# A change to a kernel

A Trainium2 kernel in raw Bass. Each change is traced through the code before it is run; then its result is given, and at the end why.

## The inputs

From the reference program:

~~~python
kernel_name = 'mk_seq_postln_d1_jaxref_r4_d74a36'
~~~

The reference program's inputs, by name, type and shape:

~~~text
L0_attn_x: float32 [4, 2048, 256]
L0_attn_W1q: float32 [256, 256]
L0_attn_b1q: float32 [256]
L0_attn_W2q: float32 [256, 256]
L0_attn_b2q: float32 [256]
L0_attn_W1k: float32 [256, 256]
L0_attn_b1k: float32 [256]
L0_attn_W2k: float32 [256, 256]
L0_attn_b2k: float32 [256]
L0_attn_W1v: float32 [256, 256]
L0_attn_b1v: float32 [256]
L0_attn_W2v: float32 [256, 256]
L0_attn_b2v: float32 [256]
L0_attn_ln_w: float32 [256]
L0_attn_ln_b: float32 [256]
L0_ffn_ln_gamma: float32 [256]
L0_ffn_ln_beta: float32 [256]
L0_ffn_mu: float32 [256, 16, 16]
L0_ffn_scale: float32 [1]
L0_ffn_w1: float32 [16, 256, 64]
L0_ffn_b1: float32 [16, 64]
L0_ffn_w2: float32 [16, 64, 256]
L0_ffn_b2: float32 [16, 256]
~~~

## The kernel

This version passes the check below. Parts that the changes do not touch are left out, as marked.

~~~python
from contextlib import ExitStack
import concourse.bass as bass
from concourse import mybir
F32 = mybir.dt.float32
F32R = mybir.dt.float32r
ALU = mybir.AluOpType
ACT = mybir.ActivationFunctionType
P = 128
GT = 4
LN_EPS = 1e-5
NORM_EPS = 1e-12
BANK = 512
QUAD, FOUR = 32, 4
def build(nc, x, xT, W1q, b1q, W2qT_b, W1k, b1k, W2kT_b, W1v, b1v, W2v, b2v, ln_w, ln_b,
          gamma, beta, mu, scale, w1, b1, w2, b2, out):
    B, T, D = x.shape
# ... lines 17 to 19 left out
    KB = D // P
    SB = ES // P
    TILES = B * T // P
    GROUPS = TILES // GT
    GB = GROUPS // B
# ... lines 25 to 30 left out
    out_t = out.rearrange("b (t p) d -> p (b t) d", p=P)
    top = ExitStack()
    with top:
# ... lines 34 to 38 left out
        with nc.sbuf_tensor("ET_hi", [P, GROUPS, SB * GT, P], F32R) as place:
            ET_hi = place
        x1_all = sb("x1_all", [P, TILES, D])
# ... lines 42 to 50 left out
        xn = [xn_all[:, q * GT * (D + 1):(q + 1) * GT * (D + 1)].rearrange("p (t d) -> p t d", t=GT)
# ... lines 52 to 86 left out
        PAIRS = E // 2
# ... lines 88 to 109 left out
        def take_statistics(dve, a, r):
            dve.wait_ge(chunk_done, GT * a + 2 * r + 2)
            nc.vector.bn_stats(st_o[:, r, :], out_pair(r).rearrange("p t d -> p d t")).then_inc(o_stats, 1)
        def take_deviation(dve, a, r):
            dve.wait_ge(o_stats, 2 * a + r + 1)
            nc.vector.tensor_scalar(ve_o[:, 2 * r:2 * r + 2],
                                    st_o[:, r, :].rearrange("p (t s) -> p t s", s=3)[:, :, 2],
                                    1.0 / D, LN_EPS * SCORE_DIV2, ALU.mult, ALU.add).then_inc(o_ve, 1)
        def weight_out(a, c):
            mean = st_o[:, c // 2, 3 * (c % 2) + 1:3 * (c % 2) + 2]
            nc.vector.scalar_tensor_tensor(out=out_tile(c), in0=out_tile(c), scalar=mean, in1=lnw_rows[:, :],
                                           op0=ALU.subtract, op1=ALU.mult).then_inc(o_weighted, 1)
        def add_out(dve, a, c):
# ... lines 123 to 127 left out
            nc.vector.scalar_tensor_tensor(out=z, in0=out_tile(c), scalar=rs_o[:, c:c + 1], in1=z,
                                           op0=ALU.mult, op1=ALU.add).then_inc(z_ready, 1)
# ... lines 130 to 135 left out
        def invert_o(pool, a, r):
            pool.wait_ge(o_ve, 2 * a + r + 1)
            pair = slice(2 * r, 2 * r + 2)
            pool.tensor_tensor(rs_o[:, pair], ve_o[:, pair], minus_half[:, pair], ALU.pow).then_inc(o_rs, 1)
        def pair_moments(st):
            return st.rearrange("p r (t s) -> p (r t) s", s=3)
        def z_deviation(dve, a, p):
# ... lines 143 to 145 left out
            nc.vector.tensor_scalar(ve_z[:, p, :], pair_moments(st_z[:, p, :, :])[:, :, 2], 1.0 / D, LN_EPS,
                                    ALU.mult, ALU.add).then_inc(z_ve, 1)
# ... lines 148 to 152 left out
        def apply_z(act, a, p, tiles):
            act.wait_ge(z_shift, a + 1)
            for t in tiles:
                xt = x1_all[:, bass.ds(GT * a + t, 1), :].rearrange("p o d -> p (o d)")
                nc.scalar.activation(xt, xt, ACT.Identity, scale=r_z[:, p, t:t + 1],
                                     bias=nm_z[:, p, t:t + 1]).then_inc(x1_ready, 1)
# ... lines 159 to 161 left out
        def invert_x1(pool, a, p):
            pool.wait_ge(z_rs, a + 1)
            pool.tensor_tensor(vinv[:, :], r_z[:, p, :], r_z[:, p, :], ALU.mult).then_inc(z_vinv, 1)
            pool.wait_ge(z_vinv, a + 1)
            pool.tensor_tensor(var_x1[:, :], var_z[:, p, :], vinv[:, :], ALU.mult).then_inc(x1_var, 1)
            pool.wait_ge(x1_var, a + 1)
            pool.tensor_tensor(ve_x1[:, :], var_x1[:, :], eps_cols[:, :], ALU.add).then_inc(x1_ve, 1)
# ... lines 169 to 171 left out
        def scale_tokens(k, q):
            for t in range(GT):
                tile = GT * k + t
                nc.vector.scalar_tensor_tensor(
                    out=xn[q][:, t, 0:D], in0=x1_all[:, bass.ds(tile, 1), :].rearrange("p o d -> p (o d)"),
                    scalar=r2_all[:, bass.ds(tile, 1)], in1=g_rows[:, :],
                    op0=ALU.mult, op1=ALU.mult).then_inc(tok_scaled, 1)
        def add_beta(engine, k, q):
            if k == 1:
                engine.wait_ge(tok_weighted, 1)
            else:
                engine.wait_ge(tok_scaled, GT if k == 0 else GT * k)
            engine.tensor_tensor(xn[q][:, :, 0:D], xn[q][:, :, 0:D],
                               b_rows[:, :].unsqueeze(1).to_broadcast([P, GT, D]), ALU.add).then_inc(xn_ready, 1)
# ... lines 186 to 191 left out
        def floor_norms(dve, k, q):
            dve.wait_ge(n2_ready, GT * k + GT + 1)
            nc.vector.tensor_scalar(n2_low[:, q, :], n2[:, q, :], NORM_EPS ** 2, None, ALU.max
                                    ).then_inc(n2_floored, 1)
# ... lines 196 to 198 left out
        def turn_xn(pe, k, q):
# ... lines 200 to 202 left out
            for kb in range(KB):
                for t in range(GT):
                    last = nc.tensor.transpose(xnT_ps[kb][:, t * P:(t + 1) * P],
                                               xn[q][:, t, kb * P:(kb + 1) * P], ident[:, :])
            last.then_inc(xnT_done, 1)
        def round_xnT(act, k, q):
# ... lines 209 to 216 stand in the diff
        with ExitStack() as attn:
            def asb(name, shape, dt=F32):
                return sb(name, shape, dt, attn)
# ... lines 220 to 222 left out
            staged = x1_all[:, TILES - 16:TILES, :].rearrange("p t d -> p (t d)")
# ... lines 224 to 347 left out
            K_SLOT, V_SLOT = 0, 3
# ... lines 349 to 352 left out
            tail_hi = [state_hi, h_hi[:, K_SLOT, :, 0:D], h_hi[:, K_SLOT, :, D:2 * D], h_hi[:, V_SLOT, :, 0:D]]
            tail_lo = [state_lo, h_lo[:, K_SLOT, :, 0:D], h_lo[:, K_SLOT, :, D:2 * D], h_lo[:, V_SLOT, :, 0:D]]
# ... lines 355 to 368 left out
            def _(sp):
                def load_x(g):
                    sp.dma_start(x1_all[:, bass.ds(g * GT, GT), :], x_t[:, bass.ds(g * GT, GT), :]).then_inc(x_loaded, 16)
# ... lines 372 to 417 left out
            def _(pool):
# ... lines 419 to 436 left out
                def add_ln_b(g, pairs=range(2)):
# ... lines 438 to 440 left out
                    for r in pairs:
                        xp = x1_all[:, bass.ds(g * GT + 2 * r, 2), :]
                        pool.tensor_tensor(xp, xp, lnb_rows[:, :].unsqueeze(1).to_broadcast([P, 2, D]),
                                           ALU.add).then_inc(xb_ready, 1)
# ... lines 445 to 448 left out
                def split_ktok(g, m):
                    pool.wait_ge(ktok_rounded, 2 * g + m + 1)
                    pair = slice(2 * m, 2 * m + 2)
                    pool.tensor_tensor(ktok_lo[:, pair, :], k_tok[:, pair, 0:D], ktok_hi[:, pair, :].bitcast(F32),
                                       ALU.subtract).then_inc(ktok_split, 1)
                def split_v(g, m):
                    pool.wait_ge(v_rounded, 2 * g + m + 1)
                    pair = slice(2 * m, 2 * m + 2)
                    pool.tensor_tensor(v_lo[:, pair, :], v_tok[:, pair, :], v_hi[:, pair, :].bitcast(F32),
                                       ALU.subtract).then_inc(v_split, 1)
                def split_vsum(g, m):
                    pool.wait_ge(vsum_rounded, 2 * g + m + 1)
                    pair = slice(2 * m, 2 * m + 2)
# ... lines 462 to 466 left out
                def scale_mu():
                    pool.wait_ge(mu_copied, 1)
                    pool.tensor_tensor(mu_unit[:, :, :], mu_in[:, :, :],
                                       mu_rows_sb.unsqueeze(1).to_broadcast([P, KB, ES]), ALU.mult
# ... lines 471 to 475 left out
                def weight_tokens(q):
                    pool.wait_ge(tok_divided, GT)
                    pool.tensor_tensor(xn[q][:, :, 0:D], xn[q][:, :, 0:D],
                                       g_rows[:, :].unsqueeze(1).to_broadcast([P, GT, D]), ALU.mult
                                       ).then_inc(tok_weighted, 1)
# ... lines 481 to 488 stand in the diff
                        split_vsum(a, 0)
                    if attend and settle:
                        invert_z(pool, a - 1, j % 2)
                        invert_x1(pool, a - 1, j % 2)
                    if attend and not settle:
# ... lines 494 to 498 left out
                    if attend and settle:
# ... lines 500 to 530 left out
            def _(act):
# ... lines 532 to 535 left out
                def bias(n, m):
# ... lines 537 to 546 left out
                def hidden(g, j, n, m):
# ... lines 548 to 552 left out
                    nc.scalar.activation(exact, ps, ACT.Gelu, bias=bias(n, m)).then_inc(h_rounded, 1)
# ... lines 554 to 557 left out
                def round_ktok(g):
# ... lines 559 to 561 left out
                    for m in range(2):
                        pair = slice(2 * m, 2 * m + 2)
                        nc.scalar.copy(ktok_hi[:, pair, :], k_tok[:, pair, 0:D]).then_inc(ktok_rounded, 1)
                def round_vsum(g, m):
                    act.wait_ge(v_summed, GT * g + 2 * m + 1)
                    pair = slice(2 * m, 2 * m + 2)
                    nc.scalar.copy(vsum_hi[:, pair, :], v_sum[:, pair, :]).then_inc(vsum_rounded, 1)
                def round_v(g, m):
                    act.wait_ge(v_biased, 2 * g + m + 1)
                    pair = slice(2 * m, 2 * m + 2)
                    nc.scalar.copy(v_hi[:, pair, :], v_tok[:, pair, :]).then_inc(v_rounded, 1)
# ... lines 573 to 576 left out
                def round_state(ba, i, to=state_hi):
                    act.wait_ge(state_updated, CB * ba + i)
                    nc.scalar.copy(to[:, :, :], state_halves).then_inc(state_rounded, 1)
                def divide_tokens(k, q, tiles):
# ... lines 581 to 583 left out
                    for t in tiles:
                        tile = GT * k + t
                        nc.scalar.activation(xn[q][:, t, 0:D], x1_all[:, tile, :], ACT.Copy,
                                             scale=r2_all[:, tile:tile + 1]).then_inc(tok_divided, 1)
# ... lines 588 to 592 left out
                def mu_factors():
                    act.wait_ge(mu_rs, 1)
                    nc.scalar.activation(mu_fac[:, :], mu_inv[:, :], ACT.Copy, scale=scale_col[:, :]).then_inc(mu_scaled, 1)
                    act.wait_ge(mu_scaled, 1)
                    for sblk in range(SB):
                        nc.scalar.activation(mu_diag[:, sblk, :], ident[:, :], ACT.Copy,
                                             scale=mu_fac[:, sblk:sblk + 1]).then_inc(mu_spread, 1)
# ... lines 600 to 609 left out
                def body(g, j, ba, attend=True, project=True, settle=True, more=True):
# ... lines 611 to 629 left out
                    def follow(c):
                        i = GT * ja + c
                        if i + 1 < TB:
                            round_state(ba, i + 1)
# ... lines 634 to 637 left out
                    if attend and not settle:
                        mu_factors()
                        copy_mu_rows()
                    if attend:
                        round_masked(a)
# ... lines 643 to 650 stand in the diff
                    if attend:
                        round_vsum(a, 1)
                    hidden(g, j, WV1, 0)
                    if attend:
                        follow(1)
# ... lines 656 to 660 left out
                    if attend:
                        follow(2)
                        if settle and more:
# ... lines 664 to 683 left out
            def _(pe):
# ... lines 685 to 771 left out
                def scores(a, chunks):
                    if chunks[0] == 0:
                        if not (isinstance(a, int) and a == 0):
                            pe.wait_ge(masked_split, a)
                        pe.wait_ge(h_rounded, 6 * a + 4)
                    for c in chunks:
                        if c % 2 == 0:
                            pe.wait_ge(kT_moved[c // 2], 16 * FOUR * a + 16 * FOUR)
                        toks = slice(c * P, (c + 1) * P)
                        for kb in range(KB):
                            last = nc.tensor.matmul(scores_ps[:, toks], kT[:, c // 2, kb, c % 2, :], hq[:, kb, toks],
                                                    start=(kb == 0), stop=(kb == KB - 1))
                    if chunks[-1] == GT - 1:
                        last.then_inc(scores_done, 1)
                def read_state(ba, i, c, p, start, stop, hi=state_hi, lo=state_lo):
                    pe.wait_ge(state_split, CB * ba + i)
                    if c == 0:
                        pe.wait_ge(hkq_split, 4 * (GB * ba + i // GT) + 4)
                    toks = slice(c * P, (c + 1) * P)
                    for kb in range(KB):
                        last = split3(out_tile(c), (h_hi[:, p, kb, toks], h_lo[:, p, kb, toks]),
                                      (hi[:, kb, :], lo[:, kb, :]), start and kb == 0, stop and kb == KB - 1, shared=True)
                    return last
# ... lines 795 to 811 left out
                def carry(a, c, start):
                    pe.wait_ge(vsum_split, 2 * a + c // 2 + 1)
                    if isinstance(a, int) and a == 0 and c == 1:
                        pe.wait_ge(ones_rounded, 1)
                    nc.tensor.matmul(out_tile(c), ones_r[:, :], vsum_hi[:, c, :], start=start, stop=False,
                                     skip_group_check=True)
                    nc.tensor.matmul(out_tile(c), ones_r[:, :], vsum_lo[:, c, :], start=False, stop=False,
                                     skip_group_check=True)
                def chunk(a, ja, ba, c, p, updated=False):
# ... lines 821 to 831 left out
                    else:
                        attend_chunk(a, c, True, False)
                        carry(a, c, False)
                        last = read_state(ba, i, c, p, False, True)
# ... lines 836 to 838 left out
                def last_chunks(a, ja, ba, p):
                    i = GT * ja
                    def update(c):
                        pe.wait_ge(state_split, CB * ba + i + c)
                        update_state(a, c, False)
# ... lines 844 to 852 stand in the diff
                    scores(a, (0, 1))
                    update(0)
                    scores(a, (2, 3))
# ... lines 856 to 890 left out
                def body(g, j, ba, attend=True, project=True, settle=True, more=True):
# ... lines 892 to 904 left out
                    if opening:
                        scores(a, (0, 1))
                    elif attend:
                        scores(a, range(GT))
                    if not attend:
# ... lines 910 to 917 stand in the diff
                    if opening:
                        update_state(a, 0, True)
                    elif attend:
                        chunk(a, ja, ba, 0, p)
                    hidden(g, j, WV1, 0)
                    if opening:
                        chunk(a, ja, ba, 0, p, updated=True)
                    if attend:
                        chunk(a, ja, ba, 1, p)
# ... lines 927 to 945 left out
            def _(dve):
# ... lines 947 to 952 left out
                def bias(n, m):
# ... lines 954 to 972 left out
                def spread_b2k():
                    dve.wait_ge(fold_loaded, 16 * 2)
                    for kb in range(KB):
                        nc.vector.tensor_scalar(b2k_wide[:, kb, :], ones[:, :], w2k_in[:, kb, D:D + 1], None,
                                                ALU.mult).then_inc(b2k_spread, 1)
# ... lines 978 to 996 left out
                def bias_v(g, j, m):
# ... lines 998 to 1000 left out
                    nc.vector.tensor_tensor(v_tok[:, 2 * m:2 * m + 2, :],
                                            job_bank(j, V2[m])[:, :].rearrange("p (t d) -> p t d", t=2),
                                            b2v_rows[:, :].unsqueeze(1).to_broadcast([P, 2, D]),
                                            ALU.add).then_inc(v_biased, 1)
# ... lines 1005 to 1018 left out
                def close_sum(g, j):
                    if j < GB - 1:
                        dve.wait_ge(v_summed, GT * g + GT - 1)
                        dve.wait_ge(vsum_split, 2 * g + 1)
                        nc.vector.scalar_tensor_tensor(out=v_sum[:, 0, :], in0=v_tok[:, GT - 1, :],
                                                       scalar=k_tok[:, GT - 1, D:D + 1], in1=v_sum[:, GT - 1, :],
                                                       op0=ALU.mult, op1=ALU.add).then_inc(v_summed, 1)
# ... lines 1026 to 1036 left out
                def split_state(ba, i, hi=state_hi, lo=state_lo):
                    dve.wait_ge(state_rounded, CB * ba + i)
# ... lines 1039 to 1044 left out
                def exponent_shift():
                    dve.wait_ge(moe_loaded, 16 * 6)
                    nc.vector.tensor_scalar(shift[:, :], scale_col[:, :], -1.0, None, ALU.mult).then_inc(scale_neg, 1)
                    dve.wait_ge(scale_neg, 1)
                    nc.vector.tensor_tensor(shift[:, :], shift[:, :], scale_col[:, :], ALU.min).then_inc(shift_ready, 1)
                def body(g, j, ba, attend=True, project=True, settle=True, more=True):
                    a, ja = g - 1, (j - 1) % GB
                    p = ja % 2
                    def follow(c):
                        i = GT * ja + c + 1
                        if i < TB:
                            split_state(ba, i)
# ... lines 1057 to 1062 left out
                    if attend:
                        split_masked(a)
                    if attend:
                        sum_v(a, ja, 1)
# ... lines 1067 to 1077 stand in the diff
                        exponent_shift()
                    if attend:
                        if settle:
                            shift_z(dve, a - 1, 1 - p)
                        pair_statistics(dve, a, 0)
                        follow(1)
# ... lines 1084 to 1123 left out
                        z_statistics(a, p, 1)
                        z_deviation(dve, a, p)
                def last_body(a, ba):
# ... lines 1127 to 1132 stand in the diff
                    tail_state(2)
                    sum_v(a, ja, 2)
# ... lines 1135 to 1143 stand in the diff
                split_first_x()
                dve.wait_ge(masks_ready, 1)
                spread_b2k()
# ... lines 1147 to 1151 left out
                body(1, 1, 0, settle=False)
                with dve.Fori(0, B - 1) as b:
# ... lines 1154 to 1166 left out
        with ExitStack() as moe:
            def msb(name, shape, dt=F32):
                return sb(name, shape, dt, moe)
            def msem(name):
                return sem(name, moe)
            with nc.sbuf_tensor("ET_lo", [P, GROUPS, SB * GT, P], F32R) as place:
# ... lines 1173 to 1175 left out
            rinv = msb("rinv", [P, TILES])
            blank = msb("blank", [P, 12])
            with nc.sbuf_tensor("x1_over_xnT", [P, 2, GT, D], F32) as place:
# ... lines 1179 to 1183 left out
            SPLIT = (1, 2, 3)
            FIRST = GB * SPLIT[0]
            SPLIT_GROUPS = range(FIRST, GB * SPLIT[-1] + GB)
            AGAIN = 2 * GB
            x1_spill = nc.dram_tensor("x1_spill", [len(SPLIT_GROUPS), P, GT, D], F32, kind="Internal").ap()
            x1_again = [e_turn[0][:, :, :, :, :].rearrange("p f s t c -> p (f s t c)"),
# ... lines 1190 to 1193 left out
            x1_again = {FIRST + n: place.rearrange("p (t d) -> p t d", d=D) for n, place in enumerate(x1_again)}
            x1_spilled = [msem(f"x1_spilled{i}") for i in range(2)]
            x1_reloaded = [msem(f"x1_reloaded{i}") for i in range(2)]
            e_rounded = msem("e_rounded")
            e_split = msem("e_split")
            so_split = msem("so_split")
# ... lines 1200 to 1205 left out
            with nc.sbuf_tensor("so_hi", [P, B, SB, D], F32R) as place:
                so_hi = place
            w1_sb = msb("w1_sb", [P, KB, E, H])
            w1_loaded = msem("w1_loaded")
            w2_loaded = msem("w2_loaded")
            ones_set = msem("ones_set")
            logits_done = msem("logits_done")
            e_ready = msem("e_ready")
            e_turned = msem("e_turned")
            e_moved = [msem(f"e_moved{i}") for i in range(2)]
            tile_folded = msem("tile_folded")
            half_folded = msem("half_folded")
            rinv_ready = msem("rinv_ready")
            colinv_ready = msem("colinv_ready")
            slot_in_ready = msem("slot_in_ready")
            slot_in_turned = msem("slot_in_turned")
            slot_inT_ready = msem("slot_inT_ready")
# ... lines 1223 to 1228 left out
            hs_block = [hs.rearrange("p r (b e s) -> p r b e s", b=B, e=2)[w * H:(w + 1) * H, :, :, w, :]
                        for w in range(2)]
            hs_blank = [hs.rearrange("p r (b e s) -> p r b e s", b=B, e=2)[w * H:(w + 1) * H, :, :, 1 - w, :]
                        for w in range(2)]
            hs_blanked = msem("hs_blanked")
# ... lines 1234 to 1236 left out
            hs_done = msem("hs_done")
            hs_biased = msem("hs_biased")
            hs_ready = msem("hs_ready")
            soT_done = msem("soT_done")
            soT_ready = msem("soT_ready")
# ... lines 1242 to 1252 stand in the diff
            y_added = msem("y_added")
            y_stats = msem("y_stats")
# ... lines 1255 to 1266 stand in the diff
                for kb in range(KB):
                    sp.dma_start(w1_sb[:, kb, :, :], w1[:, kb * P:(kb + 1) * P, :].rearrange("e p h -> p e h")
                                 ).then_inc(w1_loaded, 16)
                def exchange_e(g):
                    sp.wait_ge(e_turned, GT * g + 2 * GT)
                    for j in range(FOUR):
                        quad = slice(QUAD * j, QUAD * j + QUAD)
# ... lines 1274 to 1276 left out
                def spill_x1(g):
# ... lines 1278 to 1281 left out
                    sp.dma_start(x1_spill[n], x1_all[:, GT * g:GT * g + GT, :]).then_inc(x1_spilled[n % 2], 16)
                def reload_x1(g):
# ... lines 1284 to 1294 left out
                    sp.dma_start(x1_again[g], x1_spill[n]).then_inc(x1_reloaded[n % 2], 16)
                for g in range(GROUPS):
                    if g + GB - 1 in SPLIT_GROUPS:
# ... lines 1298 to 1304 left out
                for g in range(FIRST, AGAIN):
                    reload_x1(g)
                for k in range(LAST):
# ... lines 1308 to 1324 stand in the diff
                    pool.wait_ge(e_rounded, g - FIRST + 1)
                    exact = ET_all[:, g, :, :]
                    pool.tensor_tensor(ET_lo[:, g, :, :], exact, ET_hi[:, g, :, :].bitcast(F32), ALU.subtract
                                       ).then_inc(e_split, 1)
                def route(b, last):
                    for q in range(GB):
# ... lines 1331 to 1335 left out
                        if not (last and q >= GB - 3):
                            add_beta(pool, GB * b + q + 3, (q + 3) % GB)
                        if GB * b + q - 2 in SPLIT_GROUPS and not (last and q == GB - 1):
                            split_e(GB * b + q - 2)
                        if b == 0 and q == 0:
                            xp = x1_all[:, GT * (GROUPS - 1) + 2:GT * GROUPS, :]
                            pool.tensor_tensor(xp, xp, lnb_rows[:, :].unsqueeze(1).to_broadcast([P, 2, D]),
                                               ALU.add).then_inc(xb_ready, 1)
# ... lines 1344 to 1353 left out
                for b in range(1, B - 1):
                    route(b, last=False)
                route(B - 1, last=True)
# ... lines 1357 to 1360 left out
                    pool.memset(hs_blank[w], 0.0).then_inc(hs_blanked, 1)
                pool.wait_ge(hs_blanked, 2)
                for g in range(GROUPS - GB + 1, GROUPS):
# ... lines 1364 to 1381 stand in the diff
                    tiles = slice(2 * pair, 2 * pair + 2)
# ... lines 1383 to 1390 stand in the diff
            def _(act):
                def exps(b, t):
                    q = t // GT % GB
# ... lines 1394 to 1396 left out
                    nc.scalar.activation(e_tok[:, t % 4, :], log_ps[t % 2][:, 0:ES], ACT.Exp, bias=shift[:, :],
                                         scale=xinv[:, q, t % GT:t % GT + 1],
# ... lines 1399 to 1441 left out
                route(B - 1, last=True)
                for half in range(2):
# ... lines 1444 to 1446 left out
                    pairs = slice(half * PAIRS // 2, (half + 1) * PAIRS // 2)
                    nc.scalar.activation(hs[:, pairs, :], hs[:, pairs, :], ACT.Gelu).then_inc(hs_ready, 1)
                round_e(GROUPS - 1)
                for n in range(4):
                    act.wait_ge(so_done, n + 1)
                    nc.scalar.copy(so_hi[:, n, :, :] if n in SPLIT else so[:, n, :, :], so_ps[n][:, :].rearrange("p (s d) -> p s d", s=SB)
# ... lines 1453 to 1483 stand in the diff
                    q = t // GT % GB
                    toks = slice((t % GT) * P, (t % GT + 1) * P)
                    if t % GT == 0:
# ... lines 1487 to 1536 left out
                for r in range(PAIRS):
                    pe.wait_ge(slot_inT_ready, SB * B + 1 + r // 4)
# ... lines 1539 to 1555 left out
                for n in range(B):
                    pe.wait_ge(soT_ready, 3 * B + n + 1)
# ... lines 1558 to 1565 left out
                for k in range(GROUPS):
                    for t in range(GT):
                        if k == 0:
                            pe.wait_ge(so_ready, t + 1)
                        if k > 1 and t < SUMMED:
                            pe.wait_ge(y_summed, SUMMED * (k - 2) + t + 1)
# ... lines 1572 to 1591 left out
            def _(dve):
# ... lines 1593 to 1641 left out
                def normalise_slots(b):
                    if b < B - 1:
                        dve.wait_ge(tile_folded, TB * b + 2 * TB)
                    for s in range(SB):
# ... lines 1646 to 1651 left out
                        nc.vector.tensor_scalar(slot_in[:, s, :], fold_ps(b)[s][:, 0:D], colinv[:, s:s + 1], None,
                                                ALU.mult).then_inc(slot_in_ready, 1)
                    nc.vector.reciprocal(rinv[:, bass.ds(TB * b, TB)], rsum[:, bass.ds(TB * b, TB)]
                                         ).then_inc(rinv_ready, 1)
# ... lines 1656 to 1669 left out
                for half in range(2):
                    dve.wait_ge(hs_done, half + 1)
                    pairs = slice(half * PAIRS // 2, (half + 1) * PAIRS // 2)
                    for w in range(2):
                        rows = slice(w * H, (w + 1) * H)
                        ps = bank[2 + half][rows, :].rearrange("p (r b e s) -> p r b e s", b=B, e=2, s=S)
                        nc.vector.tensor_tensor(hs_block[w][:, pairs, :, :], ps[:, :, :, w, :],
                                                b1T[rows, pairs].unsqueeze(2).unsqueeze(3).to_broadcast(
                                                    [H, PAIRS // 2, B, S]), ALU.add).then_inc(hs_biased, 1)
                for half in range(2):
                    for db in range(KB):
                        dve.wait_ge(soT_done, KB * half + db + 1)
                        eh = slice(half * E // 2, (half + 1) * E // 2)
                        for n in range(B):
                            nc.vector.tensor_tensor(
                                soT[:, db, n, half * P:(half + 1) * P].rearrange("p (r e s) -> p r e s", e=2, s=S),
                                bank[(4, 0)[db] + half][:, :].rearrange("p (r n e s) -> p r n e s", n=B, e=2, s=S
                                                                        )[:, :, n, :, :],
                                b2T[:, db, eh].rearrange("p (r e) -> p r e", e=2).unsqueeze(3
                                    ).to_broadcast([P, PAIRS // 2, 2, S]), ALU.add).then_inc(soT_ready, 1)
                for n in SO_ORDER:
                    dve.wait_ge(so_ready, n + 1)
# ... lines 1692 to 1768 stand in the diff
_NAMES = ["L0_attn_" + n for n in _INS[:15]] + ["L0_ffn_" + n for n in _INS[15:]]
def kernel(**inputs):
    import numpy as _np
# ... lines 1772 to 1791 left out
~~~

## The check

Each version is built for the chip and then run in the instruction-level simulator with its race detector on. The run must end, and the outputs must be finite and agree with the reference within bounds. A version can fail by a data race, a semaphore race, a deadlock, NaN or inf, wrong values, a read of memory that it has not written, or a refusal by the build. The simulator fills memory that was never written with NaN and refuses most reads of bytes that still belong to an earlier tile.

## Change 1, to the kernel above

~~~diff
--- before.py
+++ after.py
@@ -209,8 +209,8 @@
             act.wait_ge(xnT_done, k + 1)
             for kb in range(KB):
                 nc.scalar.copy(xnT_hi[q % 2][:, kb, :], xnT_ps[kb][:, :]).then_inc(xnT_rounded, 1)
-        def split_xnT(dve, k, q):
-            for kb in range(KB):
+        def split_xnT(dve, k, q, halves=range(KB)):
+            for kb in halves:
                 dve.wait_ge(xnT_rounded, KB * k + kb + 1)
                 nc.vector.tensor_tensor(xnT_lo[q % 2][:, kb, :], xnT_ps[kb][:, :],
                                         xnT_hi[q % 2][:, kb, :].bitcast(F32), ALU.subtract).then_inc(xnT_split, 1)
@@ -481,8 +481,8 @@
                 def body(g, j, ba, attend=True, project=True, settle=True, more=True):
                     a = g - 1
                     if not project:
+                        add_beta(pool, 1, 1)
                         split_vsum(a, 1)
-                        add_beta(pool, 1, 1)
                         invert_norms(pool, 0, 0, minus_half[:, :])
                         return
                     if attend:
@@ -643,8 +643,10 @@
                     else:
                         round_m()
                     hidden(g, j, WQ1, 0)
+                    if attend and not settle:
+                        follow(0)
                     hidden(g, j, WQ1, 1)
-                    if attend:
+                    if attend and settle:
                         follow(0)
                     if attend and not settle:
                         round_mu()
@@ -844,9 +846,9 @@
                     def read(c):
                         if c % 2 == 0:
                             pe.wait_ge(z_ready, GT * a + c + 2)
-                        carry(a, c, c % 2 == 0)
-                        read_state(ba, i + c, c, p, False, False, tail_hi[c], tail_lo[c])
+                        read_state(ba, i + c, c, p, c % 2 == 0, False, tail_hi[c], tail_lo[c])
                     def attend(c):
+                        carry(a, c, False)
                         attend_chunk(a, c, False, True).then_inc(chunk_done, 1)
                     pe.wait_ge(k_biased, GT * a + GT)
                     turn_xn(pe, 0, 0)
@@ -910,8 +912,8 @@
                         fold_weights()
                     hidden(g, j, WQ1, 0)
                     if opening:
+                        scores(a, (2, 3))
                         spread_mu_factors()
-                        scores(a, (2, 3))
                     hidden(g, j, WQ1, 1)
                     if opening:
                         pe.wait_ge(mu_copied, 1)
@@ -1067,11 +1069,14 @@
                         sum_v(a, ja, 2)
                     if not attend:
                         split_m()
+                    if attend and not settle:
+                        follow(0)
                     split_h(g, j, WQ1, 0)
                     if not more:
                         scale_tokens(0, 0)
                     if attend:
-                        follow(0)
+                        if settle:
+                            follow(0)
                         close_sum(a, ja)
                     split_h(g, j, WQ1, 1)
                     if not attend:
@@ -1127,6 +1132,7 @@
                     ja, p = (GB - 1), (GB - 1) % 2
                     def tail_state(c):
                         split_state(ba, GT * ja + c, tail_hi[c], tail_lo[c])
+                    floor_norms(dve, 0, 0)
                     tail_state(1)
                     mask_scores(a)
                     sum_v(a, ja, 1)
@@ -1135,9 +1141,9 @@
                     split_masked(a)
                     add_out(dve, a - 1, 2)
                     add_out(dve, a - 1, 3)
+                    split_xnT(dve, 0, 0, (0,))
                     tail_state(3)
-                    floor_norms(dve, 0, 0)
-                    split_xnT(dve, 0, 0)
+                    split_xnT(dve, 0, 0, (1,))
                     dve.wait_ge(v_split, 2 * GROUPS)
                     scale_tokens(2, 2)
                 split_weight(WK1)
@@ -1242,11 +1248,15 @@
             so_ps = [bank[n] for n in (6, 7, 2, 3)]
             so_done = msem("so_done")
             so_ready = msem("so_ready")
-            y = xn
+            y = {k: x1_again[k] if k in SPLIT_GROUPS else x1_all[:, GT * k:GT * k + GT, :] for k in range(GROUPS)}
+            scaled = [xn[q][:, GT - 1, 0:D] for q in range(GB)]
             st_y = msb("st_y", [P, 2, 2, 6])
             ve_y = msb("ve_y", [P, 2, GT])
             rs_y = msb("rs_y", [P, 2, GT])
             nm_y = msb("nm_y", [P, 2, GT])
+            drift_y = msb("drift_y", [P, 2, GT])
+            minus_one = msb("minus_one", [P, GT])
+            minus_set = msem("minus_set")
             mixed = msem("mixed")
             y_summed = msem("y_summed")
             mix_scaled = msem("mix_scaled")
@@ -1255,12 +1265,14 @@
             y_ve = msem("y_ve")
             y_rs = msem("y_rs")
             y_shift = msem("y_shift")
+            y_drift = msem("y_drift")
             y_normed = msem("y_normed")
             stored = [msem(f"stored{q}") for q in range(GB)]
             mix_ps = [bank[0:4], bank[4:8]]
             SUMMED = GT - 1
             LAST = GROUPS - 1
             last_normed = msem("last_normed")
+            last_stored = [msem(f"last_stored{pair}") for pair in range(2)]
             block = moe.enter_context(nc.Block())
             @block.sync
             def _(sp):
@@ -1308,17 +1320,22 @@
                     if k + AGAIN in SPLIT_GROUPS:
                         reload_x1(k + AGAIN)
                     sp.wait_ge(y_normed, GT * k + GT)
-                    sp.dma_start(out_t[:, GT * k:GT * k + GT, :], y[k % GB][:, :, 0:D]).then_inc(stored[k % GB], 16)
-                sp.wait_ge(last_normed, 3)
-                sp.dma_start(out_t[:, GT * LAST + 2:GT * LAST + 4, :], y[LAST % GB][:, 2:4, 0:D]
-                             ).then_inc(stored[LAST % GB], 16)
+                    if k >= GB:
+                        sp.wait_ge(stored[k % GB], 16 * (k // GB))
+                    sp.dma_start(out_t[:, GT * k:GT * k + GT, :], y[k]).then_inc(stored[k % GB], 16)
+                sp.wait_ge(last_normed, GT)
+                sp.dma_start(out_t[:, GT * LAST + 2:GT * LAST + 4, :], y[LAST][:, 2:4, :]
+                             ).then_inc(last_stored[1], 16)
+                for pair in range(2):
+                    sp.wait_ge(last_stored[pair], 16)
                 for q in range(GB):
-                    sp.wait_ge(stored[q], 16 * B + (16 if q == LAST % GB else 0))
+                    sp.wait_ge(stored[q], 16 * (B - 1 if q == LAST % GB else B))
             @block.gpsimd
             def _(pool):
                 for n, (starts, at) in enumerate(((e_ready, 2), (tile_folded, TB), (e_turned, GT),
                                                   (slot_inT_ready, SB))):
                     pool.memset(blank[:, n:n + 1], 0.0).then_inc(starts, at)
+                pool.memset(minus_one[:, :], -1.0).then_inc(minus_set, 1)
                 for q in range(GB):
                     pool.memset(xn[q][:, :, D:D + 1], 1.0).then_inc(ones_set, 1)
                 def split_e(g):
@@ -1364,18 +1381,26 @@
                     split_e(g)
                 def add_residual(k):
                     pool.wait_ge(mix_scaled, k + 1)
-                    if k > 0:
-                        pool.wait_ge(y_shift, k)
-                    yk = y[k % GB][:, SUMMED, 0:D]
-                    x1 = x1_all[:, GT * k + SUMMED, :]
                     if k in SPLIT_GROUPS:
                         pool.wait_ge(x1_reloaded[(k - FIRST) % 2], 16 * ((k - FIRST) // 2 + 1))
-                        x1 = x1_again[k][:, SUMMED, :]
-                    pool.tensor_tensor(yk, yk, x1, ALU.add).then_inc(y_added, 1)
+                    pool.tensor_tensor(y[k][:, SUMMED, :], scaled[k % GB], y[k][:, SUMMED, :], ALU.add
+                                       ).then_inc(y_added, 1)
                 def invert_deviation(k):
+                    if k > 1:
+                        pool.wait_ge(y_normed, GT * (k - 1))
                     pool.wait_ge(y_ve, k + 1)
                     pool.tensor_tensor(rs_y[:, k % 2, :], ve_y[:, k % 2, :], minus_half[:, :], ALU.pow
                                        ).then_inc(y_rs, 1)
+                def shift_y(k):
+                    if k == 0:
+                        pool.wait_ge(minus_set, 1)
+                    pool.tensor_tensor(drift_y[:, k % 2, :],
+                                       st_y[:, k % 2, :, :].rearrange("p r (t s) -> p (r t) s", s=3)[:, :, 1],
+                                       minus_one[:, :], ALU.mult).then_inc(y_drift, 1)
+                    pool.wait_ge(y_rs, k + 1)
+                    pool.wait_ge(y_drift, k + 1)
+                    pool.tensor_tensor(nm_y[:, k % 2, :], drift_y[:, k % 2, :], rs_y[:, k % 2, :], ALU.mult
+                                       ).then_inc(y_shift, 1)
                 def invert_pair_deviation(pair):
                     pool.wait_ge(y_normed, GT * (LAST - 1))
                     pool.wait_ge(y_ve, LAST + pair + 1)
@@ -1383,8 +1408,13 @@
                     pool.tensor_tensor(rs_y[:, LAST % 2, tiles], ve_y[:, LAST % 2, tiles], minus_half[:, 0:2], ALU.pow
                                        ).then_inc(y_rs, 1)
                 for k in range(LAST):
+                    if k > 0:
+                        invert_deviation(k - 1)
                     add_residual(k)
-                    invert_deviation(k)
+                    if k > 0:
+                        shift_y(k - 1)
+                invert_deviation(LAST - 1)
+                shift_y(LAST - 1)
                 for pair in range(2):
                     invert_pair_deviation(pair)
             @block.scalar
@@ -1453,31 +1483,29 @@
                                    ).then_inc(so_ready, 1)
                 def scale_mix(k):
                     if k >= GB:
-                        act.wait_ge(stored[k % GB], 16 * (k // GB))
+                        act.wait_ge(y_added, k - GB + 1)
                     act.wait_ge(mixed, GT * k + SUMMED + 1)
                     tile = GT * k + SUMMED
-                    nc.scalar.activation(y[k % GB][:, SUMMED, 0:D], mix_ps[k % 2][SUMMED][:, 0:D], ACT.Copy,
+                    nc.scalar.activation(scaled[k % GB], mix_ps[k % 2][SUMMED][:, 0:D], ACT.Copy,
                                          scale=rinv[:, tile:tile + 1]).then_inc(mix_scaled, 1)
-                def norm_y(k):
+                def norm_y(k, tiles):
                     act.wait_ge(y_shift, k + 1)
-                    for t in range(GT):
-                        yt = y[k % GB][:, t, 0:D]
+                    for t in tiles:
+                        yt = y[k][:, t, :]
                         nc.scalar.activation(yt, yt, ACT.Identity, scale=rs_y[:, k % 2, t:t + 1],
                                              bias=nm_y[:, k % 2, t:t + 1]).then_inc(y_normed, 1)
                 act.wait_ge(rinv_ready, B)
                 for k in range(LAST):
                     scale_mix(k)
+                    if k > 1:
+                        norm_y(k - 2, (2, 3))
                     if k > 0:
-                        norm_y(k - 1)
-                norm_y(LAST - 1)
-                act.wait_ge(y_shift, LAST + 1)
-                yt = y[LAST % GB][:, 1, 0:D]
-                nc.scalar.activation(yt, yt, ACT.Identity, scale=rs_y[:, LAST % 2, 1:2],
-                                     bias=nm_y[:, LAST % 2, 1:2]).then_inc(y_normed, 1)
-                act.wait_ge(last_normed, 1)
-                act.wait_ge(y_normed, GT * LAST + 1)
-                act.dma_start(out_t[:, GT * LAST:GT * LAST + 2, :], y[LAST % GB][:, 0:2, 0:D]
-                              ).then_inc(stored[LAST % GB], 16)
+                        norm_y(k - 1, (0, 1))
+                norm_y(LAST - 2, (2, 3))
+                norm_y(LAST - 1, range(GT))
+                act.wait_ge(last_normed, 2)
+                act.dma_start(out_t[:, GT * LAST:GT * LAST + 2, :], y[LAST][:, 0:2, :]
+                              ).then_inc(last_stored[0], 16)
             @block.tensor
             def _(pe):
                 def logits(b, t):
@@ -1692,77 +1720,62 @@
                     nc.vector.tensor_tensor(so_lo[n - SPLIT[0]],
                                             so_ps[n][:, :].rearrange("p (s d) -> p s d", s=SB),
                                             so_hi[:, n, :, :].bitcast(F32), ALU.subtract).then_inc(so_split, 1)
-                def sum_y(k, tiles=range(SUMMED)):
-                    if k >= GB:
-                        dve.wait_ge(stored[k % GB], 16 * (k // GB))
+                def sum_y(k, tiles):
                     if k in SPLIT_GROUPS:
                         dve.wait_ge(x1_reloaded[(k - FIRST) % 2], 16 * ((k - FIRST) // 2 + 1))
                     for t in tiles:
                         tile = GT * k + t
                         dve.wait_ge(mixed, tile + 1)
                         nc.vector.scalar_tensor_tensor(
-                            out=y[k % GB][:, t, 0:D], in0=mix_ps[k % 2][t][:, 0:D], scalar=rinv[:, tile:tile + 1],
-                            in1=x1_again[k][:, t, :] if k in SPLIT_GROUPS else x1_all[:, tile, :],
-                            op0=ALU.mult, op1=ALU.add).then_inc(y_summed, 1)
-                def y_statistics(k):
-                    for pair in range(2):
-                        dve.wait_ge(y_summed, SUMMED * k + 2 + pair)
-                        if pair == 1:
-                            if k == LAST - 1:
-                                sum_y(LAST, (0,))
-                            dve.wait_ge(y_added, k + 1)
-                        nc.vector.bn_stats(st_y[:, k % 2, pair, :],
-                                           y[k % GB][:, 2 * pair:2 * pair + 2, 0:D].rearrange("p t d -> p d t")
-                                           ).then_inc(y_stats, 1)
+                            out=y[k][:, t, :], in0=mix_ps[k % 2][t][:, 0:D], scalar=rinv[:, tile:tile + 1],
+                            in1=y[k][:, t, :], op0=ALU.mult, op1=ALU.add).then_inc(y_summed, 1)
+                def moments(k, pairs):
+                    return st_y[:, k % 2, pairs, :].rearrange("p r (t s) -> p (r t) s", s=3)
+                def y_pair_statistics(k, pair):
+                    dve.wait_ge(y_summed, SUMMED * k + 2 * pair + (1 if pair == 1 and k < LAST else 2))
+                    if pair == 1 and k < LAST:
+                        dve.wait_ge(y_added, k + 1)
+                    if pair == 0 and k > 1:
+                        dve.wait_ge(y_shift, k - 1)
+                    nc.vector.bn_stats(st_y[:, k % 2, pair, :],
+                                       y[k][:, 2 * pair:2 * pair + 2, :].rearrange("p t d -> p d t")
+                                       ).then_inc(y_stats, 1)
+                def deviation(k):
                     dve.wait_ge(y_stats, 2 * k + 2)
-                    nc.vector.tensor_scalar(ve_y[:, k % 2, :],
-                                            st_y[:, k % 2, :, :].rearrange("p r (t s) -> p (r t) s", s=3)[:, :, 2],
-                                            1.0 / D, LN_EPS, ALU.mult, ALU.add).then_inc(y_ve, 1)
-                def shift_y(k):
-                    dve.wait_ge(y_rs, k + 1)
-                    nc.vector.scalar_tensor_tensor(
-                        out=nm_y[:, k % 2, :],
-                        in0=st_y[:, k % 2, :, :].rearrange("p r (t s) -> p (r t) s", s=3)[:, :, 1], scalar=-1.0,
-                        in1=rs_y[:, k % 2, :], op0=ALU.mult, op1=ALU.mult).then_inc(y_shift, 1)
-                dve.wait_ge(rinv_ready, B)
-                def pair_statistics_y(pair):
-                    st = st_y[:, LAST % 2, pair, :]
-                    dve.wait_ge(y_summed, SUMMED * LAST + 2 * pair + 2)
-                    nc.vector.bn_stats(st, y[LAST % GB][:, 2 * pair:2 * pair + 2, 0:D].rearrange("p t d -> p d t")
-                                       ).then_inc(y_stats, 1)
+                    st = moments(k, slice(0, 2))
+                    nc.vector.tensor_scalar(ve_y[:, k % 2, :], st[:, :, 2], 1.0 / D, LN_EPS, ALU.mult, ALU.add
+                                            ).then_inc(y_ve, 1)
+                def pair_deviation(pair):
                     dve.wait_ge(y_stats, 2 * LAST + pair + 1)
                     nc.vector.tensor_scalar(ve_y[:, LAST % 2, 2 * pair:2 * pair + 2],
-                                            st.rearrange("p (t s) -> p t s", s=3)[:, :, 2],
+                                            moments(LAST, slice(pair, pair + 1))[:, :, 2],
                                             1.0 / D, LN_EPS, ALU.mult, ALU.add).then_inc(y_ve, 1)
-                def shift_pair_y(pair):
-                    dve.wait_ge(y_rs, LAST + pair + 1)
-                    tiles = slice(2 * pair, 2 * pair + 2)
-                    nc.vector.scalar_tensor_tensor(
-                        out=nm_y[:, LAST % 2, tiles],
-                        in0=st_y[:, LAST % 2, pair, :].rearrange("p (t s) -> p t s", s=3)[:, :, 1], scalar=-1.0,
-                        in1=rs_y[:, LAST % 2, tiles], op0=ALU.mult, op1=ALU.mult).then_inc(y_shift, 1)
                 def norm_last_y(t):
                     pair = t // 2
                     dve.wait_ge(y_rs, LAST + pair + 1)
-                    yt = y[LAST % GB][:, t, 0:D]
+                    yt = y[LAST][:, t, :]
                     mean = st_y[:, LAST % 2, pair, 3 * (t % 2) + 1:3 * (t % 2) + 2]
                     nc.vector.tensor_scalar(yt, yt, mean, rs_y[:, LAST % 2, t:t + 1],
                                             ALU.subtract, ALU.mult).then_inc(last_normed, 1)
+                dve.wait_ge(rinv_ready, B)
                 for k in range(LAST):
-                    sum_y(k)
+                    sum_y(k, (0,))
                     if k > 0:
-                        shift_y(k - 1)
-                    y_statistics(k)
+                        y_pair_statistics(k - 1, 1)
+                        deviation(k - 1)
+                    sum_y(k, (1, 2))
+                    y_pair_statistics(k, 0)
+                sum_y(LAST, (0,))
+                y_pair_statistics(LAST - 1, 1)
+                deviation(LAST - 1)
                 sum_y(LAST, (1,))
-                pair_statistics_y(0)
-                sum_y(LAST, (2,))
-                shift_y(LAST - 1)
-                sum_y(LAST, (3,))
-                pair_statistics_y(1)
-                shift_pair_y(0)
-                norm_last_y(0)
-                norm_last_y(2)
-                norm_last_y(3)
+                y_pair_statistics(LAST, 0)
+                pair_deviation(0)
+                sum_y(LAST, (2, 3))
+                y_pair_statistics(LAST, 1)
+                pair_deviation(1)
+                for t in range(GT):
+                    norm_last_y(t)
         return nc
 _INS = ["x", "W1q", "b1q", "W2q", "b2q", "W1k", "b1k", "W2k", "b2k", "W1v", "b1v", "W2v", "b2v", "ln_w", "ln_b",
         "ln_gamma", "ln_beta", "mu", "scale", "w1", "b1", "w2", "b2"]
~~~

### Trace

1. Inventory.
- `split_xnT` gains `halves`; same waits, `xnT_lo`, `xnT_split`.
- Pool's last attention body: `add_beta(pool, 1, 1)` now precedes `split_vsum(a, 1)`.
- ACT and DVE, the `settle=False` body only: `follow(0)` moves ahead of `hidden(WQ1, 1)` and `split_h(WQ1, 0)`.
- PE tail: `read_state` opens the bank, `carry` moves into `attend`. PE opening: `scores(a, (2, 3))` precedes `spread_mu_factors`.
- DVE tail: `floor_norms` goes first, `split_xnT` is cut in two around `tail_state(3)`.
- Last phase: `y` becomes in-place views of `x1_all` / `x1_again`; `scaled` in `xn`; new `drift_y`, `minus_one`, `minus_set`, `y_drift`, `last_stored`.
- SP, Pool, ACT and DVE final loops are restructured.

2. `split_xnT`. Calls with (0,) and (1,) wait for `KB * k + kb + 1`, that is 1 and 2 for k=0 with KB two. Each half is written once and `xnT_split` rises in the old order. The default still covers all other callers.

3. Opening body, PE against ACT. Could `follow(0)` block? ACT's `round_state(ba, 1)` waits for `state_updated` 1. PE order: `hidden(WQ1,0)`, `scores(2,3)`, spread, `hidden(WQ1,1)`, `wait mu_copied`, `update_state(a, 0, True)`. ACT issues `copy_mu_rows` before `round_masked` and before `hidden(WQ1,0)`, so `mu_copied` does not depend on `follow(0)`. DVE's `split_state(ba, 1)` waits only for ACT's rounding. PE's `hidden(WQ1,1)` would have to need DVE's `split_h(WQ1,0)` to close a cycle; its waits are left out. The printed lines show no cycle.

4. Scores before spread. `scores(2,3)` waits for `kT_moved[1]`, supplied by the transfer path; `mu_factors` on ACT depends on `mu_rs`, not on the scores. ACT runs `mu_factors` and `copy_mu_rows` before `round_masked`, and both PE jobs precede anything that consumes them. Either order is live.

5. Tail accumulation. Two out tiles share a bank pair-wise, so a second start would clear the first group's bits, as the Trainium skill's PSUM page states. Now `read_state(..., c % 2 == 0, False, ...)` starts for c=0 and 2 only, and inside it `start and kb == 0` limits that to the first block. c=1 and 3 find cleared bits and overwrite. `carry(a, c, False)` then adds in `attend(c)`, before the closing `attend_chunk(a, c, False, True)`. Every term is still added once. `hkq_split` is awaited at c==0 and each read has its own `state_split` wait. The inside of `split3` is left out, but it already takes a start argument with `shared=True`.

6. Pool tail. `add_beta(1,1)` waits for `tok_weighted` 1. Its producer `weight_tokens` is on Pool itself, with call sites unseen; in the passing order only `split_vsum(a,1)` lay between, so the producer is not moved behind it. The PE carry for c=2 now waits slightly longer, but `add_beta` does not need that carry.

7. DVE tail. `floor_norms(0,0)` waits for `n2_ready` 5 before `mask_scores(a)`. If ACT produced those norms only after `round_masked` of this body, a cycle would form; ACT's last body is left out. `scale_tokens(0, 0)` ran in the preceding `not more` body and `turn_xn(pe, 0, 0)` is early in PE's tail, so xn group 0 is ready early. The same residual doubt covers splitting half 0 before `tail_state(3)`. No printed line makes a cycle.

8. Where does `y` live? `ET_hi` is allocated and released immediately before `x1_all`, with 64 KiB each if GROUPS=16, so it appears to overlay `x1_all`; groups in SPLIT (4..15 with GB=4) are spilled and reloaded elsewhere. `y[0..3]` are x1_all groups 0..3, which the old code read as x1 in this phase, so their contents are valid. `y[4..15]` are the `x1_again` places. Does a later reload overwrite a place whose y is not yet stored? The enumeration gives each of the twelve groups an own place; 4..7 are loaded up front and 8..15 at k=0..7. The lines naming eight places are left out; the four early ones match `e_turn` and the two `x1_over_xnT` halves, leaving eight gated on k, consistent with space freed by mixing group k. If one were `x1_all` group 0..3, y would be lost; nothing printed says so.

9. Producers before reads. `sum_y` waits for `x1_reloaded` when split; `add_residual` does too, before reading `y[k][:, SUMMED, :]`. `scaled[k % GB]` is written by ACT, awaited through `mix_scaled`; its reuse waits for `y_added` k-GB+1: k=4 waits 1, k=14 waits 11. Correct.

10. DVE loop by hand. k=0: sum tile 0, sum 1,2, `y_summed` 3, statistics pair 0 wait 2. k=1: sum tile 0 (4), pair 1 of group 0 waits 3 and `y_added` 1, deviation waits `y_stats` 2. k=2: pair 0 waits `y_shift` 1. LAST=15: sums bring 46, 47, 48, 49; pair waits are 47 and 49. `moments(LAST, slice(pair, pair+1))` gives two columns. `y_stats` waits 31 and 32 match.

11. Slot reuse. `st_y` slot k%2: pair 0 of k waits for `y_shift` k-1, meaning group k-2's shift is complete, which covers Pool's mean read, and through `y_rs` and `y_ve` the deviation too. `rs_y`, `nm_y` and `drift_y`: `invert_deviation(k)` waits for `y_normed` 4(k-1), so group k-2 is wholly normed; `shift_y(k)` follows it on Pool. k=2 waits 4. The last pairs wait 4*14=56 before reusing slot 1, last used by group 13. Covered.

12. Pool RAW: drift to nm is guarded by `y_drift` k+1, rs by `y_rs` k+1, `minus_one` by `minus_set`. The mean read follows `y_ve` k+1 in `invert_deviation(k)`. Operands are fp32 SBUF, legal on GpSimd. Result is -mean times rs, the old shift.

13. Liveness, middle k=5. ACT `scale_mix(5)` raises `mix_scaled` 6. Pool: invert(4) needs `y_ve` 5 from DVE trip 5, which needs `y_added` 5 from Pool trip 4; then residual 5, then shift(4). ACT norms 3's last two, then 4's first two on `y_shift` 5. DVE's pair 0 of 5 needs `y_shift` 4, from Pool trip 4. No cycle. After the loop: shift(14) needs `y_ve` 15, whose `y_added` 15 came in Pool trip 14.

14. Does `y_normed` stay in group order? ACT emits 0:(0,1), 0:(2,3), 1:(0,1), ..., 13:(2,3), 14 all; total 60. SP's wait 4k+4 therefore identifies whole groups.

15. Stores. Each `stored[q]` has one DMA in flight, guarded by 16*(k//GB). Final counts: q=3 gets groups 3, 7, 11, so 16*(B-1)=48; the others 64. Group 15 uses `last_stored[0]` from ACT after `last_normed` 2 (tiles 0,1 in DVE order) and `[1]` from SP after 4. Each semaphore has one incrementer. `norm_last_y` writes after the statistics completed through `y_stats`.

16. PE's waits `SUMMED * (k - 2) + t + 1` still see sums in tile order. Space growth is 48 bytes per partition; four semaphores are added, total unseen.

17. Weighing. The riskiest new access is the in-place y in reloaded places, guarded by `x1_reloaded` and by what appear to be separate places; residual doubts are unseen reload targets and the unseen ACT tail order for `floor_norms`. No printed fault stands, so a pass is forecast.

Verdict before the run: it passes the check (chance of passing: 80 in 100).

### Result

The version passed the check. It also gave the right result on a Trainium2 chip.

## Why change 1 passed

A near version failed with a semaphore race:

~~~text
SemaphoreRace: Activation (I-5401) increments semaphore 240:stored3 from 48 to 64 and is not ordered after SP (I-4440)'s wait for it >= 32, which can be met by SP (I-4428) (incremented it to 32) and also by this update: on hardware the wait may pass after either.
~~~

From that version to this one:

~~~diff
--- before.py
+++ after.py
@@ -1273,5 +1273,5 @@
             LAST = GROUPS - 1
             last_normed = msem("last_normed")
-            last_stored = msem("last_stored")
+            last_stored = [msem(f"last_stored{pair}") for pair in range(2)]
             block = moe.enter_context(nc.Block())
             @block.sync
@@ -1326,8 +1326,9 @@
                 sp.wait_ge(last_normed, GT)
                 sp.dma_start(out_t[:, GT * LAST + 2:GT * LAST + 4, :], y[LAST][:, 2:4, :]
-                             ).then_inc(last_stored, 16)
-                sp.wait_ge(last_stored, 16)
+                             ).then_inc(last_stored[1], 16)
+                for pair in range(2):
+                    sp.wait_ge(last_stored[pair], 16)
                 for q in range(GB):
-                    sp.wait_ge(stored[q], 16 * B)
+                    sp.wait_ge(stored[q], 16 * (B - 1 if q == LAST % GB else B))
             @block.gpsimd
             def _(pool):
@@ -1505,5 +1506,5 @@
                 act.wait_ge(last_normed, 2)
                 act.dma_start(out_t[:, GT * LAST:GT * LAST + 2, :], y[LAST][:, 0:2, :]
-                              ).then_inc(stored[LAST % GB], 16)
+                              ).then_inc(last_stored[0], 16)
             @block.tensor
             def _(pe):
~~~

The place most easily broken is the last store. SP's loop now waits on its own counters, `sp.wait_ge(stored[k % GB], 16 * (k // GB))`. For `stored[3]` the stores of groups 3, 7 and 11 bring 16, 32 and 48, and k=11 waits for 32.

In the near version ACT's final `dma_start` raised the same semaphore from 48 to 64. ACT waits there for `last_normed` 2, which comes from DVE. Through the reload of group 15 that count follows SP's program only as far as `reload_x1` in trip 7, before the store of group 7. Nothing placed ACT's increment after SP's wait for 32, or after the increments which that wait counts, and the message names that pair.

The parent also let ACT raise `stored[LAST % GB]`. There `sum_y(LAST, ...)` made DVE wait for `stored[3]` >= 48, and ACT's store followed DVE through `last_normed`. Writing `y` in place removed the need for that wait, and the wait went.

This version gives the two last stores `last_stored[0]` and `last_stored[1]`, so SP alone raises `stored[3]`, and the final wait is 16 * (B - 1) = 48. The deciding rule, from the message, is that no unordered increment may be able to meet a wait in place of one that the wait counts. The Trainium skill's DMA page gives the hardware reason: engines finish independently, so DMAs sharing a semaphore can fill each other's counts.

The trace in hindsight. The forecast was right. Step 15 decided it: "Each semaphore has one incrementer" holds for `stored` and both `last_stored`, with finals 48, 64, 64, 64 and 16 each. It did not say that the removed DVE wait had once ordered ACT's increment.

The counts recomputed (46 to 49, 31 and 32, 56, 60, 48 bytes) agree with the code.

Steps 3, 6, 7 and 8 leaned on left-out lines: the hidden-layer waits, the caller of `weight_tokens`, ACT's tail order and the places behind `x1_again`. The pass shows no deadlock there and no `y` lost to a reload.

To carry over. When a change removes a wait on a DMA semaphore that a second queue also raises, check each remaining wait on it for an increment that nothing now orders after it or after the increments it counts. Here a separate semaphore for each last store keeps the counts apart.
